# A change to a kernel

A Trainium2 kernel in Tile for eight cores. Each change is traced through the code before it is run; then its result is given, and at the end why.

## The kernel

This version passes the check below.

~~~python
import contextlib
from concourse import mybir
import concourse.bass as bass
from concourse.libnrt import PhysicalAddress, get_dma_mask_from_physical, logical_to_physical_core_id
F32 = mybir.dt.float32
BF = mybir.dt.bfloat16
I32 = mybir.dt.int32
U32 = mybir.dt.uint32
AF = mybir.ActivationFunctionType
OP = mybir.AluOpType
AX = mybir.AxisListType
ET = mybir.EngineType
EPS = 1e-5
NT = 15
PIECES = ((0, 2), (2, 4), (4, 6), (6, 7), (7, 8))
def input_shard_spec():
    return {"L0_attn_x": (("core_a", "core_b", "hbm"), None, None)}
def kernel(tc, ins, outs):
    nc = tc.nc
    x, out = ins["L0_attn_x"], outs[0]
    V, S, G, P, Y = nc.vector, nc.scalar, nc.gpsimd, nc.tensor, nc.sync
    with contextlib.ExitStack() as es:
        cpool = es.enter_context(tc.sbuf_pool(name="consts", bufs=1))
        wk = es.enter_context(tc.sbuf_pool(name="work", bufs=2))
        pp = es.enter_context(tc.psum_pool(name="ps", bufs=1))
        dr = es.enter_context(tc.tile_pool(name="dr", bufs=1, space=bass.MemoryType.DRAM))
        man = es.enter_context(contextlib.ExitStack())
        man.enter_context(tc.manual_schedule(engines={ET.PE, ET.Activation, ET.Pool}))
        def C(shape, dt, name):
            return cpool.tile(shape, dt, name=name)
        NB = {"mm": 3, "la": 2, "st": 2, "o": 1}
        def PS(tag):
            return pp.tile([128, 512], F32, name=tag, tag=tag, bufs=NB[tag])
        X = C([128, 8, 256], BF, "X")
        vn = C([4, 128], BF, "vn")
        vr = C([10, 128], BF, "vr")
        cwn = C([6, 512], BF, "cwn")
        Wdn = C([8, 256], BF, "Wdn")
        Wn = C([128, 10, 256], BF, "Wn")
        Won = C([128, 2, 512], BF, "Won")
        fW = C([128, 16, 256], BF, "fW")
        fb = C([1, 8, 256], BF, "fb")
        h8 = C([128, 3, 8], BF, "h8")
        sg = C([8, 256], BF, "sg")
        ipw = ins["L0_attn_in_proj_w"]
        def rows_of(name):
            return ins[name][:].rearrange("(a p) -> a p", p=128)
        Y.dma_start(out=X[:, 0:4, :], in_=x[0, :, :].rearrange("(t p) d -> p t d", p=128))
        Y.dma_start(out=vn[0:2, :], in_=rows_of("L0_attn_norm_w"))
        Y.dma_start(out=vn[2:4, :], in_=rows_of("L0_attn_norm_b"))
        Y.dma_start(out=X[:, 4:8, :], in_=x[1, :, :].rearrange("(t p) d -> p t d", p=128))
        S.dma_start(out=Wn[:, 4:10, :], in_=ipw[512:1280, :].rearrange("(t p) d -> p t d", p=128))
        S.dma_start(out=h8[:, 1, :], in_=ins["L0_attn_A_log"][:].partition_broadcast(128))
        Y.dma_start(out=cwn[:], in_=ins["L0_attn_conv_w"][:, :].rearrange("(a p) k -> a (p k)", p=128))
        Y.dma_start(out=vr[0:6, :], in_=rows_of("L0_attn_conv_b"))
        Y.dma_start(out=vr[6:10, :], in_=rows_of("L0_attn_rms_w"))
        Y.dma_start(out=Wn[:, 0:4, :], in_=ipw[0:512, :].rearrange("(t p) d -> p t d", p=128))
        Y.dma_start(out=Won[:], in_=ins["L0_attn_out_proj_w"][:, :].rearrange("(t p) c -> p t c", p=128))
        Y.dma_start(out=fW[:], in_=ins["L0_ffn_W"][:, :, :].rearrange("e (k p) n -> p (e k) n", p=128))
        Y.dma_start(out=fb[:], in_=ins["L0_ffn_b"][:, :].rearrange("(o e) n -> o e n", o=1))
        idb = C([128, 128], BF, "idb")
        G.memset(idb[:], 1.0)
        G.affine_select(out=idb[:], in_=idb[:], compare_op=OP.is_equal, fill=0.0, base=0, pattern=[[-1, 128]], channel_multiplier=1)
        G.dma_start(out=Wdn[:], in_=ipw[1280:1288, :])
        G.dma_start(out=sg[:], in_=ins["L0_ffn_tile_sigs"][:, :])
        G.dma_start(out=h8[:, 0, :], in_=ins["L0_attn_dt_bias"][:].partition_broadcast(128))
        G.dma_start(out=h8[:, 2, :], in_=ins["L0_attn_D"][:].partition_broadcast(128))
        onf = C([128, 128], F32, "onf")
        G.memset(onf[:], 1.0)
        onb = C([128, 128], BF, "onb")
        G.memset(onb[:], 1.0)
        zero = C([128, 256], BF, "zero")
        G.memset(zero[:], 0.0)
        U = C([128, 128], F32, "U")
        G.affine_select(out=U[:], in_=onf[:], compare_op=OP.is_ge, fill=0.0, base=0, pattern=[[1, 128]], channel_multiplier=-1)
        SL = C([128, 128], F32, "SL")
        G.affine_select(out=SL[:], in_=onf[:], compare_op=OP.is_gt, fill=0.0, base=0, pattern=[[-1, 128]], channel_multiplier=1)
        SLb = C([128, 128], BF, "SLb")
        G.affine_select(out=SLb[:], in_=onb[:], compare_op=OP.is_gt, fill=0.0, base=0, pattern=[[-1, 128]], channel_multiplier=1)
        SUb = C([128, 128], BF, "SUb")
        G.affine_select(out=SUb[:], in_=onb[:], compare_op=OP.is_gt, fill=0.0, base=0, pattern=[[1, 128]], channel_multiplier=-1)
        PRE = C([128, 12, 516], BF, "PRE")
        G.memset(PRE[:, :, 0:3], 0.0)
        thr = C([128, 8, 8], F32, "thr")
        G.iota(thr[:], pattern=[[0, 8], [128, 8]], base=0, channel_multiplier=0, allow_small_or_imprecise_dtypes=True)
        before = C([128, 8, 8], F32, "before")
        G.memset(before[:], 128.0)
        G.affine_select(out=before[:], in_=before[:], compare_op=OP.is_gt, fill=0.0, base=0, pattern=[[1, 8], [-1, 8]], channel_multiplier=0)
        slot = C([128, NT, 8], F32, "slot")
        G.iota(slot[:], pattern=[[128, NT], [0, 8]], base=0, channel_multiplier=0, allow_small_or_imprecise_dtypes=True)
        tie = C([128, 64], F32, "tie")
        G.iota(tie[:].rearrange("p (t e) -> p t e", e=8), pattern=[[0, 8], [-1, 8]], base=8, channel_multiplier=0, allow_small_or_imprecise_dtypes=True)
        eps = C([128, 1], F32, "eps")
        G.memset(eps[:], EPS)
        U8 = C([128, 128, 8], BF, "U8")
        G.affine_select(out=U8[:], in_=onb[:, 0:1].unsqueeze(2).to_broadcast([128, 128, 8]), compare_op=OP.is_ge, fill=0.0, base=0, pattern=[[1, 128], [0, 8]], channel_multiplier=-1)
        wl = C([128, 3, 64], F32, "wl")
        G.memset(wl[:], 0.0)
        onr = C([128, 1], BF, "onr")
        G.memset(onr[:], 1.0 / 512)
        eA = C([128, 8], F32, "eA")
        S.activation(eA[:], h8[:, 1, :], AF.Exp)
        warm = C([128, 1], F32, "warm")
        S.activation(warm[:], onf[:, 0:1], AF.Sqrt)
        hot = C([128, 512], BF, "hot")
        V.memset(hot[:], 0.0)
        def heat(n):
            for _ in range(n):
                ph = PS("o")
                P.matmul(ph[:], lhsT=hot[:, 0:128], rhs=hot[:], start=True, stop=True)
        def tr(dst, srcs):
            pt = PS("mm")
            ptb = pt[:].bitcast(BF).rearrange("p (k c) -> p k c", k=2)
            for i, src in enumerate(srcs):
                for k in range(2):
                    P.transpose(ptb[:, k, i * 128:(i + 1) * 128], src(k), idb[:])
            S.activation(dst, ptb[:, :, 0:128 * len(srcs)], AF.Copy)
        WT = C([128, 2, 1280], BF, "WT")
        WdT = C([128, 2, 8], BF, "WdT")
        xT = C([128, 2, 1024], BF, "xT")
        def wtr(c0, n):
            tr(WT[:, :, 128 * c0:128 * (c0 + n)], [lambda k, c=c: Wn[:, c, 128 * k:128 * k + 128] for c in range(c0, c0 + n)])
        mv = C([128, 8, 2], F32, "mv")
        st = C([128, 8, 6], F32, "st")
        rr = C([128, 2, 8], F32, "rr")
        rv = C([128, 2, 8], F32, "rv")
        XH = C([128, 8, 256], BF, "XH")
        XN = C([128, 8, 256], BF, "XN")
        xnT = C([128, 2, 1024], BF, "xnT")
        def stats(b):
            tb = slice(4 * b, 4 * b + 4)
            for t in range(4 * b, 4 * b + 4):
                V.bn_stats(out=st[:, t, :], in_=X[:, t, :])
            for t in range(4 * b, 4 * b + 4):
                V.bn_aggr(out=mv[:, t, :], in_=st[:, t, :])
            V.tensor_scalar(rr[:, 0, tb], mv[:, tb, 1], EPS, None, OP.add)
            V.scalar_tensor_tensor(out=rr[:, 1, tb], in0=rr[:, 0, tb], scalar=EPS, in1=mv[:, tb, 1], op0=OP.mult, op1=OP.add)
        def norm(b):
            tb = slice(4 * b, 4 * b + 4)
            S.activation(rv[:, :, tb], rr[:, :, tb], AF.Sqrt)
            V.reciprocal(out=rv[:, :, tb], in_=rv[:, :, tb])
            for t in range(4 * b, 4 * b + 4):
                V.tensor_scalar(XH[:, t, :], X[:, t, :], mv[:, t, 0:1], rv[:, 1, t:t + 1], OP.subtract, OP.mult)
        def flip(b):
            pt = PS("mm")
            ptb = pt[:].bitcast(BF).rearrange("p (k c) -> p k c", k=2)
            for i in range(4):
                for k in range(2):
                    P.transpose(ptb[:, k, i * 128:(i + 1) * 128], XH[:, 4 * b + i, k * 128:(k + 1) * 128], idb[:])
            for k in range(2):
                V.tensor_scalar(xnT[:, k, 512 * b:512 * b + 512], ptb[:, k, :], nw[:, k:k + 1], nb[:, k:k + 1], OP.mult, OP.add)
        def pre(b, cts, eng):
            for ct in cts:
                pq = PS("mm")
                for k in range(2):
                    P.matmul(pq[:], lhsT=WT[:, k, 512 + 128 * ct:640 + 128 * ct], rhs=xnT[:, k, 512 * b:512 * b + 512], start=k == 0, stop=k == 1)
                if eng is S:
                    S.activation(PRE[:, 6 * b + ct, 3:515], pq[:], AF.Copy)
                else:
                    V.tensor_copy(out=PRE[:, 6 * b + ct, 3:515], in_=pq[:])
        def xtr(b):
            tr(xT[:, :, 512 * b:512 * b + 512], [lambda k, t=t: X[:, t, 128 * k:128 * k + 128] for t in range(4 * b, 4 * b + 4)])
        heat(5)
        stats(0)
        norm(0)
        wtr(8, 2)
        heat(2)
        vec = C([128, 40], F32, "vec")
        nw, nb, cb, rw, cwv = vec[:, 0:2], vec[:, 2:4], vec[:, 4:10], vec[:, 10:14], vec[:, 14:38]
        pvn = PS("la")
        pvnb = pvn[:].bitcast(BF)
        P.transpose(pvnb[:, 0:4], vn[:], idb[:4, :4])
        V.tensor_copy(out=vec[:, 0:4], in_=pvnb[:, 0:4])
        flip(0)
        wtr(4, 4)
        stats(1)
        norm(1)
        S.activation(warm[:], onf[:, 0:1], AF.Softplus)
        sa = C([8, 256], F32, "sa")
        sn = C([8, 256], F32, "sn")
        sm = C([8, 1], F32, "sm")
        sp = C([8, 256], BF, "sp")
        V.tensor_scalar(sa[:], sg[:], 0.0, None, OP.is_gt)
        V.scalar_tensor_tensor(out=sn[:], in0=sg[:], scalar=0.0, in1=sa[:], op0=OP.is_lt, op1=OP.subtract)
        V.reduce_sum(out=sm[:], in_=sn[:], axis=AX.X)
        V.tensor_scalar(sm[:], sm[:], 1.0 / 256, None, OP.mult)
        V.tensor_scalar(sp[:], sn[:], sm[:], -1.0, OP.subtract, OP.mult)
        pre(0, (4, 5), S)
        xtr(0)
        pv = PS("la")
        pvb = pv[:].bitcast(BF)
        cw3 = cwn[:].rearrange("a (p k) -> a p k", k=4)
        for k in range(4):
            P.transpose(pvb[:, 14 + 6 * k:20 + 6 * k], cw3[:, :, k], idb[:6, :6])
        P.transpose(pvb[:, 4:14], vr[:], idb[:10, :10])
        for k in range(2):
            P.transpose(pvb[:, 64 + 8 * k:72 + 8 * k], Wdn[:, 128 * k:128 * k + 128], idb[:8, :8])
            P.transpose(pvb[:, 80 + 8 * k:88 + 8 * k], sp[:, 128 * k:128 * k + 128], idb[:8, :8])
        V.tensor_copy(out=vec[:, 4:38], in_=pvb[:, 4:38])
        sT = C([128, 2, 8], BF, "sT")
        V.tensor_copy(out=sT[:], in_=pvb[:, 80:96].rearrange("p (k c) -> p k c", k=2))
        V.tensor_copy(out=WdT[:], in_=pvb[:, 64:80].rearrange("p (k c) -> p k c", k=2))
        dg = C([128, 6, 4, 128], BF, "dg")
        cwv3 = cwv.rearrange("p (k c) -> p c k", c=6)
        for ct in (4, 5, 0, 1, 2, 3):
            G.affine_select(out=dg[:, ct, :, :], in_=cwv3[:, ct, :].unsqueeze(2).to_broadcast([128, 4, 128]), compare_op=OP.is_equal, fill=0.0, base=0, pattern=[[0, 4], [-1, 128]], channel_multiplier=1)
        flip(1)
        xtr(1)
        pd = PS("la")
        for t in range(8):
            for k in range(2):
                P.matmul(pd[:, 8 * t:8 * t + 8], lhsT=xnT[:, k, 128 * t:128 * t + 128], rhs=WdT[:, k, :], start=k == 0, stop=k == 1)
        dv = C([128, 64], F32, "dv")
        V.tensor_tensor(out=dv[:].rearrange("p (t h) -> p t h", h=8), in0=pd[:, 0:64].rearrange("p (t h) -> p t h", h=8), in1=h8[:, 0, :].unsqueeze(1).to_broadcast([128, 8, 8]), op=OP.add)
        dt = C([128, 64], F32, "dt")
        S.activation(dt[:], dv[:], AF.Softplus)
        S.activation(warm[:], onf[:, 0:1], AF.Exp)
        a = C([128, 64], F32, "a")
        V.scalar_tensor_tensor(out=a[:].rearrange("p (t h) -> p t h", h=8), in0=dt[:].rearrange("p (t h) -> p t h", h=8), scalar=-1.0, in1=eA[:].unsqueeze(1).to_broadcast([128, 8, 8]), op0=OP.mult, op1=OP.mult)
        ab = C([128, 64], BF, "ab")
        V.tensor_copy(out=ab[:], in_=a[:])
        psc = PS("st")
        for t in range(8):
            for k in range(2):
                P.matmul(psc[:, 8 * t:8 * t + 8], lhsT=xT[:, k, 128 * t:128 * t + 128], rhs=sT[:, k, :], start=k == 0, stop=k == 1)
        pre(0, (0, 1, 2, 3), S)
        sc3 = psc[:, 0:64].rearrange("p (t e) -> p t e", e=8)
        mx = C([128, 8], F32, "mx")
        V.reduce_max(out=mx[:], in_=sc3, axis=AX.X)
        eq = C([128, 64], F32, "eq")
        eq3 = eq[:].rearrange("p (t e) -> p t e", e=8)
        V.tensor_tensor(out=eq3, in0=sc3, in1=mx[:].unsqueeze(2).to_broadcast([128, 8, 8]), op=OP.is_equal)
        V.tensor_tensor(out=eq[:], in0=eq[:], in1=tie[:], op=OP.mult)
        mx2 = C([128, 8], F32, "mx2")
        V.reduce_max(out=mx2[:], in_=eq3, axis=AX.X)
        mask = C([128, 64], BF, "mask")
        V.tensor_tensor(out=mask[:].rearrange("p (t e) -> p t e", e=8), in0=eq3, in1=mx2[:].unsqueeze(2).to_broadcast([128, 8, 8]), op=OP.is_equal)
        pp0 = PS("st")
        P.matmul(pp0[:, 0:64], lhsT=SUb[:], rhs=mask[:], start=True, stop=False, skip_group_check=True)
        for d in range(1, 8):
            P.matmul(pp0[:, 8 * d:64], lhsT=onb[:], rhs=mask[:, 0:64 - 8 * d], start=False, stop=d == 7, skip_group_check=True)
        for t in range(8):
            P.matmul(pp0[:, 64:72], lhsT=onb[:], rhs=mask[:, 8 * t:8 * t + 8], start=t == 0, stop=t == 7)
        g64 = C([128, 8, 8], F32, "g64")
        ntl = C([128, 8], F32, "ntl")
        V.tensor_tensor(out=g64[:], in0=pp0[:, 64:72].unsqueeze(2).to_broadcast([128, 8, 8]), in1=thr[:], op=OP.is_gt)
        V.reduce_sum(out=ntl[:], in_=g64[:], axis=AX.X)
        bas = C([128, 8], F32, "bas")
        V.tensor_tensor(out=g64[:], in0=ntl[:].unsqueeze(1).to_broadcast([128, 8, 8]), in1=before[:], op=OP.mult)
        V.reduce_sum(out=bas[:], in_=g64[:], axis=AX.X)
        ps8 = C([128, 8, 8], F32, "ps8")
        V.tensor_tensor(out=ps8[:], in0=pp0[:, 0:64].rearrange("p (t e) -> p t e", e=8), in1=bas[:].unsqueeze(1).to_broadcast([128, 8, 8]), op=OP.add)
        V.tensor_tensor(out=ps8[:], in0=ps8[:], in1=mask[:].rearrange("p (t e) -> p t e", e=8), op=OP.mult)
        posi = C([128, 8], U32, "posi")
        pos = C([128, 8], F32, "pos")
        V.reduce_sum(out=pos[:], in_=ps8[:], axis=AX.X)
        V.tensor_copy(out=posi[:], in_=pos[:])
        for t in range(8):
            V.tensor_scalar(XN[:, t, :], X[:, t, :], mv[:, t, 0:1], rv[:, 0, t:t + 1], OP.subtract, OP.mult)
        xg = dr.tile([NT * 128, 256], BF, name="xg")
        og = dr.tile([NT * 128, 256], BF, name="og")
        xgT = C([128, 2, NT * 128], BF, "xgT")
        xgs = C([128, NT, 256], BF, "xgs")
        sync = mybir.DependencyInfo(mybir.DependencyClass.Sync, mybir.DependencyReason.DATA)
        clear = Y.dma_start(out=xg[:].rearrange("(j p) d -> p j d", p=128), in_=zero[:].unsqueeze(1).to_broadcast([128, NT, 256])).ins
        puts = []
        for t in range(8):
            put = G.indirect_dma_start(out=xg[:], out_offset=bass.IndirectOffsetOnAxis(ap=posi[:, t:t + 1], axis=0), in_=XN[:, t, :], in_offset=None).ins
            for other in puts:
                tc.declare_no_dep(put, other, reason="distinct rows")
            if puts:
                tc.add_manual_dep(put, clear.name, sync, reason="rows cleared first")
            puts.append(put)
        get = Y.dma_start(out=xgs[:], in_=xg[:].rearrange("(j p) d -> p j d", p=128)).ins
        for put in puts:
            tc.add_manual_dep(get, put.name, sync, reason="all rows placed")
        Lb = C([128, 8, 8, 128], BF, "Lb")
        def decay(t):
            Ua = wk.tile([128, 128, 8], BF, name="Ua")
            V.tensor_tensor(out=Ua[:], in0=ab[:, 8 * t:8 * t + 8].unsqueeze(1).to_broadcast([128, 128, 8]), in1=U8[:], op=OP.mult)
            for hh in range(2):
                pl = PS("la")
                P.matmul(pl[:], lhsT=SLb[:], rhs=Ua[:, :, 4 * hh:4 * hh + 4].rearrange("p l h -> p h l"), start=True, stop=True)
                S.activation(Lb[:, t, 4 * hh:4 * hh + 4, :], pl[:].rearrange("p (h l) -> p h l", h=4), AF.Exp)
        order = [(4,), (5,), (0,), (1,), (2,), (3,)]
        for t in range(2):
            decay(t)
            pre(1, order[t], V)
        pa = PS("o")
        P.matmul(pa[:, 0:64], lhsT=SL[:], rhs=a[:], start=True, stop=True)
        P.matmul(pa[:, 64:128], lhsT=onf[:], rhs=a[:], start=True, stop=True)
        P.matmul(pa[0:64, 128:256], lhsT=a[:], rhs=U[:], start=True, stop=True)
        Eac = C([64, 128], BF, "Eac")
        S.activation(Eac[:], pa[0:64, 128:256], AF.Exp)
        dE = dr.tile([64, 128], BF, name="dE")
        Y.dma_start(out=dE[:], in_=Eac[:])
        Eb = C([128, 6, 8, 128], BF, "Eb")
        for b in range(2):
            Y.dma_start(out=Eb[:, 3 * b:3 * b + 3, :, :], in_=dE[32 * b + 8:32 * b + 32, :].partition_broadcast(128))
        tot = C([128, 64], F32, "tot")
        V.tensor_copy(out=tot[:], in_=pa[:, 64:128])
        V.tensor_copy(out=wl[:, 0, :], in_=pa[:, 0:64])
        V.tensor_tensor(out=wl[:, 1, 0:56], in0=wl[:, 0, 0:56], in1=tot[:, 8:64], op=OP.add)
        V.tensor_tensor(out=wl[:, 2, 0:48], in0=wl[:, 1, 0:48], in1=tot[:, 16:64], op=OP.add)
        wd = C([128, 3, 64], BF, "wd")
        S.activation(wd[:], wl[:], AF.Exp)
        for t in range(2, 8):
            decay(t)
            if t < 6:
                pre(1, order[t], V)
        wtr(0, 4)
        WoT = C([128, 4, 256], BF, "WoT")
        pt = PS("mm")
        ptb = pt[:].bitcast(BF).rearrange("p (c e) -> p c e", c=4)
        for ct in range(4):
            for e in range(2):
                P.transpose(ptb[:, ct, e * 128:(e + 1) * 128], Won[:, e, ct * 128:(ct + 1) * 128], idb[:])
        for ct in range(4):
            V.tensor_scalar(WoT[:, ct, :], ptb[:, ct, :], rw[:, ct:ct + 1], None, OP.mult)
        ends = C([128, 8], F32, "ends")
        V.scalar_tensor_tensor(out=ends[:], in0=ntl[:], scalar=128.0, in1=bas[:], op0=OP.mult, op1=OP.add)
        gs = C([128, NT, 8], F32, "gs")
        V.tensor_tensor(out=gs[:], in0=slot[:], in1=ends[:].unsqueeze(1).to_broadcast([128, NT, 8]), op=OP.is_ge)
        eid = C([128, NT], F32, "eid")
        V.reduce_sum(out=eid[:], in_=gs[:], axis=AX.X)
        eidi = C([128, NT], I32, "eidi")
        V.tensor_scalar(eidi[:], eid[:], 7.0, None, OP.min)
        xB = C([128, 6, 1024], BF, "xB")
        zT = C([128, 4, 1024], BF, "zT")
        dD = C([128, 4, 128], BF, "dD")
        Dc = C([128, 4], F32, "Dc")
        G.tensor_copy(out=Dc[0:64, :], in_=h8[0:64, 2, 0:8:2])
        G.tensor_copy(out=Dc[64:128, :], in_=h8[64:128, 2, 1:8:2])
        G.affine_select(out=dD[:], in_=Dc[:].unsqueeze(2).to_broadcast([128, 4, 128]), compare_op=OP.is_equal, fill=0.0, base=0, pattern=[[0, 4], [-1, 128]], channel_multiplier=1)
        def conv(b, cts):
            tb = slice(512 * b, 512 * b + 512)
            for ct in cts:
                pq = PS("mm")
                for k in range(4):
                    P.matmul(pq[:], lhsT=dg[:, ct, k, :], rhs=PRE[:, 6 * b + ct, k:k + 512], start=k == 0, stop=k == 3)
                S.activation(xB[:, ct, tb], pq[:], AF.Silu, bias=cb[:, ct:ct + 1])
        XS = C([128, 8, 640], BF, "XS")
        prev = C([128, 6, 512], BF, "prev")
        Q = XH
        gg = xT[:].rearrange("p k (t d) -> p (k t) d", d=256)
        def masks(t):
            ts_ = slice(128 * t, 128 * t + 128)
            pcb = PS("st")
            P.matmul(pcb[:, 0:128], lhsT=xB[:, 4, ts_], rhs=xB[:, 5, ts_], start=True, stop=True)
            CB = wk.tile([128, 128], BF, name="CB")
            V.tensor_tensor(out=CB[:], in0=pcb[:, 0:128], in1=U[:], op=OP.mult)
            V.tensor_tensor(out=Lb[:, t, :, :], in0=Lb[:, t, :, :], in1=CB[:].unsqueeze(1).to_broadcast([128, 8, 128]), op=OP.mult)
            if t % 4:
                E = Eb[:, 3 * (t // 4) + t % 4 - 1, :, :]
                V.tensor_tensor(out=E, in0=E, in1=xB[:, 5, ts_].unsqueeze(1).to_broadcast([128, 8, 128]), op=OP.mult)
        def rows(t):
            ts_ = slice(128 * t, 128 * t + 128)
            pt = PS("la")
            ptb = pt[:].bitcast(BF)
            nct = 5 if t % 4 < 3 else 4
            for ct in range(nct):
                P.transpose(ptb[:, 128 * ct:128 * ct + 128], xB[:, ct, ts_], idb[:])
            V.tensor_tensor(out=XS[:, t, 0:512].rearrange("p (d h) -> p d h", h=8), in0=ptb[:, 0:512].rearrange("p (h d) -> p d h", h=8), in1=dt[:, 8 * t:8 * t + 8].unsqueeze(1).to_broadcast([128, 64, 8]), op=OP.mult)
            if nct == 5:
                S.activation(XS[:, t, 512:640], ptb[:, 512:640], AF.Copy)
        def states(b, z):
            pst = PS("o")
            for c in range(z):
                t = 4 * b + c
                xd = wk.tile([128, 512], BF, name="xd", bufs=3)
                V.tensor_tensor(out=xd[:].rearrange("p (d h) -> p d h", h=8), in0=XS[:, t, 0:512].rearrange("p (d h) -> p d h", h=8), in1=wd[:, z - c - 1, 8 * t:8 * t + 8].unsqueeze(1).to_broadcast([128, 64, 8]), op=OP.mult)
                P.matmul(pst[:], lhsT=XS[:, t, 512:640], rhs=xd[:], start=c == 0, stop=c == z - 1)
            S.activation(prev[:, 3 * b + z - 1, :], pst[:], AF.Copy)
        ygs = {}
        def head(t):
            c = t % 4
            ts_ = slice(128 * t, 128 * t + 128)
            py = PS("la")
            for h in range(8):
                ct, ph = h // 2, 64 * (h % 2)
                o = py[ph:ph + 64, 128 * ct:128 * ct + 128]
                P.matmul(o, lhsT=XS[:, t, h:512:8], rhs=Lb[:, t, h, :], start=(h < 2), stop=False, tile_position=(0, ph), skip_group_check=True)
            if c:
                for h in range(8):
                    ct, ph = h // 2, 64 * (h % 2)
                    o = py[ph:ph + 64, 128 * ct:128 * ct + 128]
                    P.matmul(o, lhsT=prev[:, 3 * (t // 4) + c - 1, h:512:8], rhs=Eb[:, 3 * (t // 4) + c - 1, h, :], start=False, stop=False, tile_position=(0, ph), skip_group_check=True)
            for ct in range(4):
                P.matmul(py[:, 128 * ct:128 * ct + 128], lhsT=dD[:, ct, :], rhs=xB[:, ct, ts_], start=False, stop=ct == 3, skip_group_check=True)
            yg = wk.tile([128, 4, 128], BF, name="yg")
            V.tensor_tensor(out=yg[:], in0=py[:].rearrange("p (a l) -> p a l", a=4), in1=zT[:, :, ts_], op=OP.mult)
            ysq = wk.tile([128, 4, 128], BF, name="ysq")
            S.activation(ysq[:], yg[:], AF.Square)
            ygs[t] = yg, ysq
        OUTs = [C([128, p1 - p0, 256], BF, f"OUT{i}") for i, (p0, p1) in enumerate(PIECES)]
        every = [C([128, 7, p1 - p0, 256], BF, f"every{i}") for i, (p0, p1) in enumerate(PIECES)]
        piece_of = {t: (i, t - p0) for i, (p0, p1) in enumerate(PIECES) for t in range(p0, p1)}
        pos_ = {}
        def tail(t):
            yg, ysq = ygs[t]
            po = PS("mm")
            for ct in range(4):
                P.matmul(po[:, 0:256], lhsT=yg[:, ct, :], rhs=WoT[:, ct, :], start=ct == 0, stop=ct == 3)
            for ct in range(4):
                P.matmul(po[:, 256:257], lhsT=ysq[:, ct, :], rhs=onr[:], start=ct == 0, stop=ct == 3)
            ms = wk.tile([128, 1], F32, name="ms")
            S.activation(ms[:], po[:, 256:257], AF.Sqrt, bias=eps[:])
            V.reciprocal(out=ms[:], in_=ms[:])
            pos_[t] = po, ms
        def final(t):
            i, j = piece_of[t]
            po, ms = pos_[t]
            o = OUTs[i][:, j, :]
            s2 = wk.tile([128, 256], BF, name="s2")
            V.scalar_tensor_tensor(out=s2[:], in0=po[:, 0:256], scalar=ms[:], in1=gg[:, t, :], op0=OP.mult, op1=OP.mult)
            V.tensor_tensor(out=o, in0=s2[:], in1=Q[:, t, :], op=OP.add)
        go = xgs
        fW4 = fW[:].rearrange("p (e k) n -> p e k n", k=2)
        def sorted_rows(j0):
            n = min(4, NT - j0)
            pt = PS("mm")
            ptb = pt[:].bitcast(BF).rearrange("p (k c) -> p k c", k=2)
            for j in range(n):
                for k in range(2):
                    P.transpose(ptb[:, k, j * 128:(j + 1) * 128], xgs[:, j0 + j, k * 128:(k + 1) * 128], idb[:])
            S.activation(xgT[:, :, 128 * j0:128 * (j0 + n)], ptb[:, :, 0:128 * n], AF.Copy)
        def ffn(j0):
            n = min(2, NT - j0)
            pf = PS("mm")
            for j in range(j0, j0 + n):
                o = pf[:, 256 * (j - j0):256 * (j - j0) + 256]
                e = P.value_load(eidi[0:1, j:j + 1], min_val=0, max_val=7)
                P.matmul(o, lhsT=onb[0:1, :], rhs=fb[:, bass.ds(e, 1), :], start=True, stop=False)
                for k in range(2):
                    P.matmul(o, lhsT=xgT[:, k, 128 * j:128 * j + 128], rhs=fW4[:, bass.ds(e, 1), k, :], start=False, stop=k == 1)
            S.activation(go[:, j0:j0 + n, :], pf[:, 0:256 * n].rearrange("p (j d) -> p j d", d=256), AF.Silu)
        def unload(j0, j1):
            Y.dma_start(out=og[128 * j0:128 * j1, :].rearrange("(j p) d -> p j d", p=128), in_=go[:, j0:j1, :])
        def unsort():
            for t in range(8):
                G.indirect_dma_start(out=gg[:, t, :], out_offset=None, in_=og[:], in_offset=bass.IndirectOffsetOnAxis(ap=posi[:, t:t + 1], axis=0))
        def gate(t, E):
            E.tensor_tensor(out=Q[:, t, :], in0=XN[:, t, :], in1=gg[:, t, :], op=OP.mult)
            E.tensor_tensor(out=Q[:, t, :], in0=Q[:, t, :], in1=X[:, t, :], op=OP.add)
        def zed1(b, ct):
            tb = slice(512 * b, 512 * b + 512)
            pq = PS("mm")
            for k in range(2):
                P.matmul(pq[:], lhsT=WT[:, k, 128 * ct:128 + 128 * ct], rhs=xnT[:, k, tb], start=k == 0, stop=k == 1)
            S.activation(zT[:, ct, tb], pq[:], AF.Silu)
        conv(0, (4, 5, 0))
        masks(0)
        conv(0, (1,))
        masks(1)
        sorted_rows(0)
        conv(0, (2,))
        masks(2)
        ffn(0)
        conv(0, (3,))
        masks(3)
        ffn(2)
        sorted_rows(4)
        conv(1, (4,))
        ffn(4)
        rows(0)
        conv(1, (5,))
        ffn(6)
        sorted_rows(8)
        unload(0, 8)
        rows(1)
        conv(1, (0,))
        ffn(8)
        rows(2)
        conv(1, (1,))
        ffn(10)
        sorted_rows(12)
        unload(8, 12)
        rows(3)
        conv(1, (2,))
        ffn(12)
        states(0, 1)
        conv(1, (3,))
        ffn(14)
        unload(12, 15)
        unsort()
        states(0, 2)
        zed1(0, 0)
        zed1(0, 1)
        masks(4)
        states(0, 3)
        zed1(0, 2)
        rows(4)
        zed1(0, 3)
        masks(5)
        rows(5)
        zed1(1, 0)
        rows(6)
        zed1(1, 1)
        masks(6)
        rows(7)
        zed1(1, 2)
        zed1(1, 3)
        masks(7)
        head(0)
        states(1, 1)
        head(1)
        tail(0)
        gate(0, V)
        final(0)
        states(1, 2)
        head(2)
        tail(1)
        gate(1, V)
        final(1)
        man.close()
        cc = es.enter_context(tc.collective(replica_groups=[list(range(8))], shared_outs=[e[:] for e in every], sems=len(PIECES)))
        def send(i):
            for arm in tc.SwitchCoreId([ET.Pool]):
                rank = arm.logical % 8
                phys = [logical_to_physical_core_id(arm.logical - rank + r, arm.node_id_4, trn_type="TRN2") for r in range(8)]
                masks_ = [get_dma_mask_from_physical(p, phys[0]) for p in phys]
                if rank:
                    to = PhysicalAddress.from_phys(phys[0], node_id=arm.node_id_4)
                    cc.remote_dma(every[i][:, rank - 1, :, :].rearrange("p t d -> p (t d)"), OUTs[i][:].rearrange("p t d -> p (t d)"), remote_sem=cc.sems[i], pid=to.pnc, routing_id=arm.pa.rid, dma_engine_mask=masks_[rank])
                else:
                    if i == 0:
                        cc.wait_entry_barrier(synchronizes=[every[0][:]])
                    cc.wait_inc(cc.sems[i], sum(bin(m).count("1") for m in masks_[1:]), acquire=[every[i][:]])
        def store(i):
            p0, p1 = PIECES[i]
            b, c0 = p0 // 4, p0 % 4
            for arm in tc.SwitchCoreId([ET.SP]):
                if arm.logical % 8 == 0:
                    o = out.rearrange("(r b) (t p) d -> b p r t d", b=2, p=128)[b]
                    Y.dma_start(out=o[:, 0, c0:c0 + p1 - p0, :], in_=OUTs[i][:])
                    for t in range(p1 - p0):
                        Y.dma_start(out=o[:, 1:8, c0 + t, :], in_=every[i][:, :, t, :])
        send(0)
        states(1, 3)
        head(3)
        tail(2)
        gate(2, V)
        final(2)
        head(4)
        tail(3)
        gate(3, V)
        final(3)
        send(1)
        head(5)
        tail(4)
        gate(4, V)
        final(4)
        head(6)
        tail(5)
        gate(5, V)
        final(5)
        send(2)
        head(7)
        tail(6)
        gate(6, V)
        final(6)
        send(3)
        tail(7)
        gate(7, V)
        final(7)
        send(4)
        for i in range(len(PIECES)):
            store(i)
~~~

## The check

Each version is built for the chip and then run in the instruction-level simulator with its race detector on. The run must end, and the outputs must be finite and agree with the reference within bounds. A version can fail by a data race, a semaphore race, a deadlock, NaN or inf, wrong values, a read of memory that it has not written, or a refusal by the build. The simulator fills memory that was never written with NaN and refuses most reads of bytes that still belong to an earlier tile. Tile gives a tile its slot at its first write; tiles of one tag take their slots in the order in which the code first writes them, while other ready work may be reordered; a deadlock over slots is found when the kernel is built.

## Change 1, to the kernel above

~~~diff
--- before.py
+++ after.py
@@ -25,7 +25,7 @@
         pp = es.enter_context(tc.psum_pool(name="ps", bufs=1))
         dr = es.enter_context(tc.tile_pool(name="dr", bufs=1, space=bass.MemoryType.DRAM))
         man = es.enter_context(contextlib.ExitStack())
-        man.enter_context(tc.manual_schedule(engines={ET.PE, ET.Activation, ET.Pool}))
+        man.enter_context(tc.manual_schedule(engines={ET.PE, ET.Activation, ET.Pool, ET.DVE}))
         def C(shape, dt, name):
             return cpool.tile(shape, dt, name=name)
         NB = {"mm": 3, "la": 2, "st": 2, "o": 1}
@@ -45,32 +45,53 @@
         ipw = ins["L0_attn_in_proj_w"]
         def rows_of(name):
             return ins[name][:].rearrange("(a p) -> a p", p=128)
-        Y.dma_start(out=X[:, 0:4, :], in_=x[0, :, :].rearrange("(t p) d -> p t d", p=128))
-        Y.dma_start(out=vn[0:2, :], in_=rows_of("L0_attn_norm_w"))
-        Y.dma_start(out=vn[2:4, :], in_=rows_of("L0_attn_norm_b"))
+        for t0 in (0, 2):
+            Y.dma_start(out=X[:, t0:t0 + 2, :], in_=x[0, 128 * t0:128 * t0 + 256, :].rearrange("(t p) d -> p t d", p=128))
+        S.dma_start(out=h8[:, 1, :], in_=ins["L0_attn_A_log"][:].partition_broadcast(128))
         Y.dma_start(out=X[:, 4:8, :], in_=x[1, :, :].rearrange("(t p) d -> p t d", p=128))
-        S.dma_start(out=Wn[:, 4:10, :], in_=ipw[512:1280, :].rearrange("(t p) d -> p t d", p=128))
-        S.dma_start(out=h8[:, 1, :], in_=ins["L0_attn_A_log"][:].partition_broadcast(128))
+        S.dma_start(out=Wn[:, 8:10, :], in_=ipw[1024:1280, :].rearrange("(t p) d -> p t d", p=128))
+        Y.dma_start(out=Wn[:, 4:8, :], in_=ipw[512:1024, :].rearrange("(t p) d -> p t d", p=128))
         Y.dma_start(out=cwn[:], in_=ins["L0_attn_conv_w"][:, :].rearrange("(a p) k -> a (p k)", p=128))
         Y.dma_start(out=vr[0:6, :], in_=rows_of("L0_attn_conv_b"))
         Y.dma_start(out=vr[6:10, :], in_=rows_of("L0_attn_rms_w"))
-        Y.dma_start(out=Wn[:, 0:4, :], in_=ipw[0:512, :].rearrange("(t p) d -> p t d", p=128))
-        Y.dma_start(out=Won[:], in_=ins["L0_attn_out_proj_w"][:, :].rearrange("(t p) c -> p t c", p=128))
-        Y.dma_start(out=fW[:], in_=ins["L0_ffn_W"][:, :, :].rearrange("e (k p) n -> p (e k) n", p=128))
-        Y.dma_start(out=fb[:], in_=ins["L0_ffn_b"][:, :].rearrange("(o e) n -> o e n", o=1))
         idb = C([128, 128], BF, "idb")
         G.memset(idb[:], 1.0)
         G.affine_select(out=idb[:], in_=idb[:], compare_op=OP.is_equal, fill=0.0, base=0, pattern=[[-1, 128]], channel_multiplier=1)
+        G.dma_start(out=sg[:], in_=ins["L0_ffn_tile_sigs"][:, :])
+        G.dma_start(out=vn[0:2, :], in_=rows_of("L0_attn_norm_w"))
+        G.dma_start(out=vn[2:4, :], in_=rows_of("L0_attn_norm_b"))
         G.dma_start(out=Wdn[:], in_=ipw[1280:1288, :])
-        G.dma_start(out=sg[:], in_=ins["L0_ffn_tile_sigs"][:, :])
         G.dma_start(out=h8[:, 0, :], in_=ins["L0_attn_dt_bias"][:].partition_broadcast(128))
-        G.dma_start(out=h8[:, 2, :], in_=ins["L0_attn_D"][:].partition_broadcast(128))
         onf = C([128, 128], F32, "onf")
         G.memset(onf[:], 1.0)
         onb = C([128, 128], BF, "onb")
         G.memset(onb[:], 1.0)
         zero = C([128, 256], BF, "zero")
         G.memset(zero[:], 0.0)
+        eps = C([128, 1], F32, "eps")
+        G.memset(eps[:], EPS)
+        PRE = C([128, 12, 516], BF, "PRE")
+        G.memset(PRE[:, :, 0:3], 0.0)
+        xg = dr.tile([NT * 128, 256], BF, name="xg")
+        og = dr.tile([NT * 128, 256], BF, name="og")
+        clear = Y.dma_start(out=xg[:].rearrange("(j p) d -> p j d", p=128), in_=zero[:].unsqueeze(1).to_broadcast([128, NT, 256])).ins
+        Y.dma_start(out=Wn[:, 0:4, :], in_=ipw[0:512, :].rearrange("(t p) d -> p t d", p=128))
+        Y.dma_start(out=Won[:], in_=ins["L0_attn_out_proj_w"][:, :].rearrange("(t p) c -> p t c", p=128))
+        Y.dma_start(out=fW[:], in_=ins["L0_ffn_W"][:, :, :].rearrange("e (k p) n -> p (e k) n", p=128))
+        Y.dma_start(out=fb[:], in_=ins["L0_ffn_b"][:, :].rearrange("(o e) n -> o e n", o=1))
+        Y.dma_start(out=h8[:, 2, :], in_=ins["L0_attn_D"][:].partition_broadcast(128))
+        sa = C([8, 256], F32, "sa")
+        sn = C([8, 256], F32, "sn")
+        sm = C([8, 1], F32, "sm")
+        sp = C([8, 256], BF, "sp")
+        def sig_a():
+            G.tensor_scalar(sa[:], sg[:], 0.0, None, OP.is_lt)
+            G.tensor_scalar(sn[:], sg[:], 0.0, None, OP.is_gt)
+            G.tensor_tensor(out=sn[:], in0=sn[:], in1=sa[:], op=OP.subtract)
+        def sig_b():
+            S.activation(sa[:], sn[:], AF.Copy, scale=1.0 / 256, accum_out=sm[:])
+        def sig_c():
+            G.tensor_scalar(sp[:], sn[:], sm[:], None, OP.subtract)
         U = C([128, 128], F32, "U")
         G.affine_select(out=U[:], in_=onf[:], compare_op=OP.is_ge, fill=0.0, base=0, pattern=[[1, 128]], channel_multiplier=-1)
         SL = C([128, 128], F32, "SL")
@@ -79,8 +100,7 @@
         G.affine_select(out=SLb[:], in_=onb[:], compare_op=OP.is_gt, fill=0.0, base=0, pattern=[[-1, 128]], channel_multiplier=1)
         SUb = C([128, 128], BF, "SUb")
         G.affine_select(out=SUb[:], in_=onb[:], compare_op=OP.is_gt, fill=0.0, base=0, pattern=[[1, 128]], channel_multiplier=-1)
-        PRE = C([128, 12, 516], BF, "PRE")
-        G.memset(PRE[:, :, 0:3], 0.0)
+        sig_a()
         thr = C([128, 8, 8], F32, "thr")
         G.iota(thr[:], pattern=[[0, 8], [128, 8]], base=0, channel_multiplier=0, allow_small_or_imprecise_dtypes=True)
         before = C([128, 8, 8], F32, "before")
@@ -90,10 +110,7 @@
         G.iota(slot[:], pattern=[[128, NT], [0, 8]], base=0, channel_multiplier=0, allow_small_or_imprecise_dtypes=True)
         tie = C([128, 64], F32, "tie")
         G.iota(tie[:].rearrange("p (t e) -> p t e", e=8), pattern=[[0, 8], [-1, 8]], base=8, channel_multiplier=0, allow_small_or_imprecise_dtypes=True)
-        eps = C([128, 1], F32, "eps")
-        G.memset(eps[:], EPS)
         U8 = C([128, 128, 8], BF, "U8")
-        G.affine_select(out=U8[:], in_=onb[:, 0:1].unsqueeze(2).to_broadcast([128, 128, 8]), compare_op=OP.is_ge, fill=0.0, base=0, pattern=[[1, 128], [0, 8]], channel_multiplier=-1)
         wl = C([128, 3, 64], F32, "wl")
         G.memset(wl[:], 0.0)
         onr = C([128, 1], BF, "onr")
@@ -101,15 +118,15 @@
         eA = C([128, 8], F32, "eA")
         S.activation(eA[:], h8[:, 1, :], AF.Exp)
         warm = C([128, 1], F32, "warm")
-        S.activation(warm[:], onf[:, 0:1], AF.Sqrt)
+        S.activation(warm[:], eA[:, 0:1], AF.Sqrt)
         hot = C([128, 512], BF, "hot")
         V.memset(hot[:], 0.0)
         def heat(n):
             for _ in range(n):
                 ph = PS("o")
                 P.matmul(ph[:], lhsT=hot[:, 0:128], rhs=hot[:], start=True, stop=True)
-        def tr(dst, srcs):
-            pt = PS("mm")
+        def tr(dst, srcs, tag="mm"):
+            pt = PS(tag)
             ptb = pt[:].bitcast(BF).rearrange("p (k c) -> p k c", k=2)
             for i, src in enumerate(srcs):
                 for k in range(2):
@@ -127,26 +144,32 @@
         XH = C([128, 8, 256], BF, "XH")
         XN = C([128, 8, 256], BF, "XN")
         xnT = C([128, 2, 1024], BF, "xnT")
-        def stats(b):
+        def bn(t):
+            V.bn_stats(out=st[:, t, :], in_=X[:, t, :])
+        def var(b):
             tb = slice(4 * b, 4 * b + 4)
-            for t in range(4 * b, 4 * b + 4):
-                V.bn_stats(out=st[:, t, :], in_=X[:, t, :])
             for t in range(4 * b, 4 * b + 4):
                 V.bn_aggr(out=mv[:, t, :], in_=st[:, t, :])
             V.tensor_scalar(rr[:, 0, tb], mv[:, tb, 1], EPS, None, OP.add)
             V.scalar_tensor_tensor(out=rr[:, 1, tb], in0=rr[:, 0, tb], scalar=EPS, in1=mv[:, tb, 1], op0=OP.mult, op1=OP.add)
-        def norm(b):
+        def root(b):
             tb = slice(4 * b, 4 * b + 4)
             S.activation(rv[:, :, tb], rr[:, :, tb], AF.Sqrt)
+        def inv(b):
+            tb = slice(4 * b, 4 * b + 4)
             V.reciprocal(out=rv[:, :, tb], in_=rv[:, :, tb])
-            for t in range(4 * b, 4 * b + 4):
-                V.tensor_scalar(XH[:, t, :], X[:, t, :], mv[:, t, 0:1], rv[:, 1, t:t + 1], OP.subtract, OP.mult)
+        def xh(t):
+            V.tensor_scalar(XH[:, t, :], X[:, t, :], mv[:, t, 0:1], rv[:, 1, t:t + 1], OP.subtract, OP.mult)
+        def xn(t):
+            G.tensor_scalar(XN[:, t, :], X[:, t, :], mv[:, t, 0:1], rv[:, 0, t:t + 1], OP.subtract, OP.mult)
         def flip(b):
             pt = PS("mm")
             ptb = pt[:].bitcast(BF).rearrange("p (k c) -> p k c", k=2)
             for i in range(4):
                 for k in range(2):
                     P.transpose(ptb[:, k, i * 128:(i + 1) * 128], XH[:, 4 * b + i, k * 128:(k + 1) * 128], idb[:])
+            return ptb
+        def affine(b, ptb):
             for k in range(2):
                 V.tensor_scalar(xnT[:, k, 512 * b:512 * b + 512], ptb[:, k, :], nw[:, k:k + 1], nb[:, k:k + 1], OP.mult, OP.add)
         def pre(b, cts, eng):
@@ -159,34 +182,41 @@
                 else:
                     V.tensor_copy(out=PRE[:, 6 * b + ct, 3:515], in_=pq[:])
         def xtr(b):
-            tr(xT[:, :, 512 * b:512 * b + 512], [lambda k, t=t: X[:, t, 128 * k:128 * k + 128] for t in range(4 * b, 4 * b + 4)])
+            tr(xT[:, :, 512 * b:512 * b + 512], [lambda k, t=t: X[:, t, 128 * k:128 * k + 128] for t in range(4 * b, 4 * b + 4)], "st")
         heat(5)
-        stats(0)
-        norm(0)
+        for t in range(4):
+            bn(t)
+        var(0)
+        root(0)
+        xtr(0)
+        sig_b()
+        sig_c()
+        G.affine_select(out=U8[:], in_=onb[:, 0:1].unsqueeze(2).to_broadcast([128, 128, 8]), compare_op=OP.is_ge, fill=0.0, base=0, pattern=[[1, 128], [0, 8]], channel_multiplier=-1)
         wtr(8, 2)
-        heat(2)
+        bn(4)
+        inv(0)
+        for t in range(4):
+            xh(t)
         vec = C([128, 40], F32, "vec")
         nw, nb, cb, rw, cwv = vec[:, 0:2], vec[:, 2:4], vec[:, 4:10], vec[:, 10:14], vec[:, 14:38]
         pvn = PS("la")
         pvnb = pvn[:].bitcast(BF)
         P.transpose(pvnb[:, 0:4], vn[:], idb[:4, :4])
         V.tensor_copy(out=vec[:, 0:4], in_=pvnb[:, 0:4])
-        flip(0)
+        xtr(1)
         wtr(4, 4)
-        stats(1)
-        norm(1)
+        f0 = flip(0)
+        bn(5)
+        bn(6)
+        affine(0, f0)
+        bn(7)
+        var(1)
+        for t in range(4):
+            xn(t)
+        pre(0, (4, 5), S)
+        root(1)
         S.activation(warm[:], onf[:, 0:1], AF.Softplus)
-        sa = C([8, 256], F32, "sa")
-        sn = C([8, 256], F32, "sn")
-        sm = C([8, 1], F32, "sm")
-        sp = C([8, 256], BF, "sp")
-        V.tensor_scalar(sa[:], sg[:], 0.0, None, OP.is_gt)
-        V.scalar_tensor_tensor(out=sn[:], in0=sg[:], scalar=0.0, in1=sa[:], op0=OP.is_lt, op1=OP.subtract)
-        V.reduce_sum(out=sm[:], in_=sn[:], axis=AX.X)
-        V.tensor_scalar(sm[:], sm[:], 1.0 / 256, None, OP.mult)
-        V.tensor_scalar(sp[:], sn[:], sm[:], -1.0, OP.subtract, OP.mult)
-        pre(0, (4, 5), S)
-        xtr(0)
+        inv(1)
         pv = PS("la")
         pvb = pv[:].bitcast(BF)
         cw3 = cwn[:].rearrange("a (p k) -> a p k", k=4)
@@ -196,73 +226,87 @@
         for k in range(2):
             P.transpose(pvb[:, 64 + 8 * k:72 + 8 * k], Wdn[:, 128 * k:128 * k + 128], idb[:8, :8])
             P.transpose(pvb[:, 80 + 8 * k:88 + 8 * k], sp[:, 128 * k:128 * k + 128], idb[:8, :8])
-        V.tensor_copy(out=vec[:, 4:38], in_=pvb[:, 4:38])
         sT = C([128, 2, 8], BF, "sT")
         V.tensor_copy(out=sT[:], in_=pvb[:, 80:96].rearrange("p (k c) -> p k c", k=2))
+        for t in range(4, 8):
+            xh(t)
+            xn(t)
         V.tensor_copy(out=WdT[:], in_=pvb[:, 64:80].rearrange("p (k c) -> p k c", k=2))
-        dg = C([128, 6, 4, 128], BF, "dg")
-        cwv3 = cwv.rearrange("p (k c) -> p c k", c=6)
-        for ct in (4, 5, 0, 1, 2, 3):
-            G.affine_select(out=dg[:, ct, :, :], in_=cwv3[:, ct, :].unsqueeze(2).to_broadcast([128, 4, 128]), compare_op=OP.is_equal, fill=0.0, base=0, pattern=[[0, 4], [-1, 128]], channel_multiplier=1)
-        flip(1)
-        xtr(1)
-        pd = PS("la")
-        for t in range(8):
-            for k in range(2):
-                P.matmul(pd[:, 8 * t:8 * t + 8], lhsT=xnT[:, k, 128 * t:128 * t + 128], rhs=WdT[:, k, :], start=k == 0, stop=k == 1)
-        dv = C([128, 64], F32, "dv")
-        V.tensor_tensor(out=dv[:].rearrange("p (t h) -> p t h", h=8), in0=pd[:, 0:64].rearrange("p (t h) -> p t h", h=8), in1=h8[:, 0, :].unsqueeze(1).to_broadcast([128, 8, 8]), op=OP.add)
-        dt = C([128, 64], F32, "dt")
-        S.activation(dt[:], dv[:], AF.Softplus)
-        S.activation(warm[:], onf[:, 0:1], AF.Exp)
-        a = C([128, 64], F32, "a")
-        V.scalar_tensor_tensor(out=a[:].rearrange("p (t h) -> p t h", h=8), in0=dt[:].rearrange("p (t h) -> p t h", h=8), scalar=-1.0, in1=eA[:].unsqueeze(1).to_broadcast([128, 8, 8]), op0=OP.mult, op1=OP.mult)
-        ab = C([128, 64], BF, "ab")
-        V.tensor_copy(out=ab[:], in_=a[:])
         psc = PS("st")
         for t in range(8):
             for k in range(2):
                 P.matmul(psc[:, 8 * t:8 * t + 8], lhsT=xT[:, k, 128 * t:128 * t + 128], rhs=sT[:, k, :], start=k == 0, stop=k == 1)
-        pre(0, (0, 1, 2, 3), S)
+        pre(0, (0, 1), S)
+        f1 = flip(1)
+        pre(0, (2,), S)
         sc3 = psc[:, 0:64].rearrange("p (t e) -> p t e", e=8)
         mx = C([128, 8], F32, "mx")
-        V.reduce_max(out=mx[:], in_=sc3, axis=AX.X)
         eq = C([128, 64], F32, "eq")
         eq3 = eq[:].rearrange("p (t e) -> p t e", e=8)
+        mx2 = C([128, 8], F32, "mx2")
+        mask = C([128, 64], BF, "mask")
+        V.reduce_max(out=mx[:], in_=sc3, axis=AX.X)
+        V.tensor_copy(out=vec[:, 4:38], in_=pvb[:, 4:38])
         V.tensor_tensor(out=eq3, in0=sc3, in1=mx[:].unsqueeze(2).to_broadcast([128, 8, 8]), op=OP.is_equal)
         V.tensor_tensor(out=eq[:], in0=eq[:], in1=tie[:], op=OP.mult)
-        mx2 = C([128, 8], F32, "mx2")
         V.reduce_max(out=mx2[:], in_=eq3, axis=AX.X)
-        mask = C([128, 64], BF, "mask")
         V.tensor_tensor(out=mask[:].rearrange("p (t e) -> p t e", e=8), in0=eq3, in1=mx2[:].unsqueeze(2).to_broadcast([128, 8, 8]), op=OP.is_equal)
+        affine(1, f1)
         pp0 = PS("st")
         P.matmul(pp0[:, 0:64], lhsT=SUb[:], rhs=mask[:], start=True, stop=False, skip_group_check=True)
         for d in range(1, 8):
             P.matmul(pp0[:, 8 * d:64], lhsT=onb[:], rhs=mask[:, 0:64 - 8 * d], start=False, stop=d == 7, skip_group_check=True)
         for t in range(8):
             P.matmul(pp0[:, 64:72], lhsT=onb[:], rhs=mask[:, 8 * t:8 * t + 8], start=t == 0, stop=t == 7)
+        pd = PS("la")
+        for t in range(8):
+            for k in range(2):
+                P.matmul(pd[:, 8 * t:8 * t + 8], lhsT=xnT[:, k, 128 * t:128 * t + 128], rhs=WdT[:, k, :], start=k == 0, stop=k == 1)
+        pre(0, (3,), S)
         g64 = C([128, 8, 8], F32, "g64")
         ntl = C([128, 8], F32, "ntl")
+        bas = C([128, 8], F32, "bas")
+        ps8 = C([128, 8, 8], F32, "ps8")
+        posi = C([128, 8], U32, "posi")
+        pos = C([128, 8], F32, "pos")
+        dv = C([128, 64], F32, "dv")
+        dt = C([128, 64], F32, "dt")
+        a = C([128, 64], F32, "a")
+        ab = C([128, 64], BF, "ab")
         V.tensor_tensor(out=g64[:], in0=pp0[:, 64:72].unsqueeze(2).to_broadcast([128, 8, 8]), in1=thr[:], op=OP.is_gt)
+        V.tensor_tensor(out=dv[:].rearrange("p (t h) -> p t h", h=8), in0=pd[:, 0:64].rearrange("p (t h) -> p t h", h=8), in1=h8[:, 0, :].unsqueeze(1).to_broadcast([128, 8, 8]), op=OP.add)
         V.reduce_sum(out=ntl[:], in_=g64[:], axis=AX.X)
-        bas = C([128, 8], F32, "bas")
+        S.activation(dt[:], dv[:], AF.Softplus)
+        S.activation(warm[:], onf[:, 0:1], AF.Exp)
         V.tensor_tensor(out=g64[:], in0=ntl[:].unsqueeze(1).to_broadcast([128, 8, 8]), in1=before[:], op=OP.mult)
         V.reduce_sum(out=bas[:], in_=g64[:], axis=AX.X)
-        ps8 = C([128, 8, 8], F32, "ps8")
+        V.scalar_tensor_tensor(out=a[:].rearrange("p (t h) -> p t h", h=8), in0=dt[:].rearrange("p (t h) -> p t h", h=8), scalar=-1.0, in1=eA[:].unsqueeze(1).to_broadcast([128, 8, 8]), op0=OP.mult, op1=OP.mult)
         V.tensor_tensor(out=ps8[:], in0=pp0[:, 0:64].rearrange("p (t e) -> p t e", e=8), in1=bas[:].unsqueeze(1).to_broadcast([128, 8, 8]), op=OP.add)
+        V.tensor_copy(out=ab[:], in_=a[:])
         V.tensor_tensor(out=ps8[:], in0=ps8[:], in1=mask[:].rearrange("p (t e) -> p t e", e=8), op=OP.mult)
-        posi = C([128, 8], U32, "posi")
-        pos = C([128, 8], F32, "pos")
+        Lb = C([128, 8, 8, 128], BF, "Lb")
+        Uas = {}
+        def spread(t):
+            Uas[t] = wk.tile([128, 128, 8], BF, name="Ua")
+            V.tensor_tensor(out=Uas[t][:], in0=ab[:, 8 * t:8 * t + 8].unsqueeze(1).to_broadcast([128, 128, 8]), in1=U8[:], op=OP.mult)
+        def decay(t):
+            for hh in range(2):
+                pl = PS("la")
+                P.matmul(pl[:], lhsT=SLb[:], rhs=Uas[t][:, :, 4 * hh:4 * hh + 4].rearrange("p l h -> p h l"), start=True, stop=True)
+                S.activation(Lb[:, t, 4 * hh:4 * hh + 4, :], pl[:].rearrange("p (h l) -> p h l", h=4), AF.Exp)
+        spread(0)
         V.reduce_sum(out=pos[:], in_=ps8[:], axis=AX.X)
+        spread(1)
         V.tensor_copy(out=posi[:], in_=pos[:])
-        for t in range(8):
-            V.tensor_scalar(XN[:, t, :], X[:, t, :], mv[:, t, 0:1], rv[:, 0, t:t + 1], OP.subtract, OP.mult)
-        xg = dr.tile([NT * 128, 256], BF, name="xg")
-        og = dr.tile([NT * 128, 256], BF, name="og")
+        dg = C([128, 6, 4, 128], BF, "dg")
+        cwv3 = cwv.rearrange("p (k c) -> p c k", c=6)
+        def diag(ct):
+            G.affine_select(out=dg[:, ct, :, :], in_=cwv3[:, ct, :].unsqueeze(2).to_broadcast([128, 4, 128]), compare_op=OP.is_equal, fill=0.0, base=0, pattern=[[0, 4], [-1, 128]], channel_multiplier=1)
+        diag(4)
+        diag(5)
         xgT = C([128, 2, NT * 128], BF, "xgT")
         xgs = C([128, NT, 256], BF, "xgs")
         sync = mybir.DependencyInfo(mybir.DependencyClass.Sync, mybir.DependencyReason.DATA)
-        clear = Y.dma_start(out=xg[:].rearrange("(j p) d -> p j d", p=128), in_=zero[:].unsqueeze(1).to_broadcast([128, NT, 256])).ins
         puts = []
         for t in range(8):
             put = G.indirect_dma_start(out=xg[:], out_offset=bass.IndirectOffsetOnAxis(ap=posi[:, t:t + 1], axis=0), in_=XN[:, t, :], in_offset=None).ins
@@ -274,40 +318,42 @@
         get = Y.dma_start(out=xgs[:], in_=xg[:].rearrange("(j p) d -> p j d", p=128)).ins
         for put in puts:
             tc.add_manual_dep(get, put.name, sync, reason="all rows placed")
-        Lb = C([128, 8, 8, 128], BF, "Lb")
-        def decay(t):
-            Ua = wk.tile([128, 128, 8], BF, name="Ua")
-            V.tensor_tensor(out=Ua[:], in0=ab[:, 8 * t:8 * t + 8].unsqueeze(1).to_broadcast([128, 128, 8]), in1=U8[:], op=OP.mult)
-            for hh in range(2):
-                pl = PS("la")
-                P.matmul(pl[:], lhsT=SLb[:], rhs=Ua[:, :, 4 * hh:4 * hh + 4].rearrange("p l h -> p h l"), start=True, stop=True)
-                S.activation(Lb[:, t, 4 * hh:4 * hh + 4, :], pl[:].rearrange("p (h l) -> p h l", h=4), AF.Exp)
+        for ct in range(4):
+            diag(ct)
         order = [(4,), (5,), (0,), (1,), (2,), (3,)]
-        for t in range(2):
-            decay(t)
-            pre(1, order[t], V)
         pa = PS("o")
-        P.matmul(pa[:, 0:64], lhsT=SL[:], rhs=a[:], start=True, stop=True)
-        P.matmul(pa[:, 64:128], lhsT=onf[:], rhs=a[:], start=True, stop=True)
-        P.matmul(pa[0:64, 128:256], lhsT=a[:], rhs=U[:], start=True, stop=True)
         Eac = C([64, 128], BF, "Eac")
-        S.activation(Eac[:], pa[0:64, 128:256], AF.Exp)
         dE = dr.tile([64, 128], BF, name="dE")
-        Y.dma_start(out=dE[:], in_=Eac[:])
         Eb = C([128, 6, 8, 128], BF, "Eb")
-        for b in range(2):
-            Y.dma_start(out=Eb[:, 3 * b:3 * b + 3, :, :], in_=dE[32 * b + 8:32 * b + 32, :].partition_broadcast(128))
         tot = C([128, 64], F32, "tot")
-        V.tensor_copy(out=tot[:], in_=pa[:, 64:128])
-        V.tensor_copy(out=wl[:, 0, :], in_=pa[:, 0:64])
-        V.tensor_tensor(out=wl[:, 1, 0:56], in0=wl[:, 0, 0:56], in1=tot[:, 8:64], op=OP.add)
-        V.tensor_tensor(out=wl[:, 2, 0:48], in0=wl[:, 1, 0:48], in1=tot[:, 16:64], op=OP.add)
         wd = C([128, 3, 64], BF, "wd")
-        S.activation(wd[:], wl[:], AF.Exp)
-        for t in range(2, 8):
+        for t in range(8):
             decay(t)
             if t < 6:
                 pre(1, order[t], V)
+            if t < 6:
+                spread(t + 2)
+            if t == 0:
+                P.matmul(pa[:, 0:64], lhsT=SL[:], rhs=a[:], start=True, stop=True)
+                P.matmul(pa[:, 64:128], lhsT=onf[:], rhs=a[:], start=True, stop=True)
+                P.matmul(pa[0:64, 128:256], lhsT=a[:], rhs=U[:], start=True, stop=True)
+            if t == 1:
+                S.activation(Eac[:], pa[0:64, 128:256], AF.Exp)
+                Y.dma_start(out=dE[:], in_=Eac[:])
+                for b in range(2):
+                    Y.dma_start(out=Eb[:, 3 * b:3 * b + 3, :, :], in_=dE[32 * b + 8:32 * b + 32, :].partition_broadcast(128))
+            if t == 2:
+                V.tensor_copy(out=tot[:], in_=pa[:, 64:128])
+                V.tensor_copy(out=wl[:, 0, :], in_=pa[:, 0:64])
+            if t == 3:
+                V.tensor_tensor(out=wl[:, 1, 0:56], in0=wl[:, 0, 0:56], in1=tot[:, 8:64], op=OP.add)
+            if t == 4:
+                V.tensor_tensor(out=wl[:, 2, 0:48], in0=wl[:, 1, 0:48], in1=tot[:, 16:64], op=OP.add)
+        S.activation(wd[:], wl[:], AF.Exp)
+        man2 = es.enter_context(contextlib.ExitStack())
+        man.close()
+        man = man2
+        man.enter_context(tc.manual_schedule(engines={ET.PE, ET.Activation, ET.Pool}))
         wtr(0, 4)
         WoT = C([128, 4, 256], BF, "WoT")
         pt = PS("mm")
~~~

### Trace

**Step 1. Hunks in order.**
- Manual schedule gains `ET.DVE`, so DVE now keeps code order.
- Loads are regrouped: `X[:, 0:4]` in two pieces, `Wn[:, 4:10]` in two, `vn` moved to the Pool queue, `h8[:, 2, :]` to SP. `eps`, `PRE` memset, `xg`, `og` and `clear` come earlier.
- Sign work moves to `sig_a/b/c` on Pool and ACT (`sa`, `sn`, `sm`, `sp`).
- `U8`'s select moves later; `warm` reads `eA`; `tr` gains a tag, and `xtr` uses "st".
- `stats`/`norm` split into `bn`, `var`, `root`, `inv`, `xh`; the DVE loop over `XN` becomes `xn` on Pool; `flip` splits off `affine`; `heat(2)` goes.
- Routing and dt work are interleaved; `vec[:, 4:38]` is copied later.
- `decay` splits into `spread` and `decay`; `diag` is split around the puts; one loop over t = 0..7 holds the `pa` work.
- The manual region closes and a second opens without DVE.

**Step 2. Load coverage.** `t0` takes 0 and 2: rows 0:256 into `X[:, 0:2]`, rows 256:512 into `X[:, 2:4]`. `Wn` is covered as 8:10 (rows 1024:1280), 4:8 (512:1024) and 0:4 (0:512). Every slice of the old version is still written. `clear` reads `zero`, whose memset stands above it. Does `h8[:, 2, :]` on SP become a cast? The Trainium skill ties casts to the GpSimd queue. The sibling line `S.dma_start(out=h8[:, 1, :], ...)` loads A_log into the same BF tile on a hardware queue, but D's own dtype line is not printed, so this stays a small doubt rather than a finding.

**Step 3. Signs.** Old: `sn` = (sg<0) − (sg>0), then `sp` = (sn − mean)·(−1), which is sign − mean(sign). New: `sa` = (sg<0), `sn` = (sg>0) − `sa` = sign. `sig_b` sums `sn`·1/256 through `accum_out=sm[:]`, so `sm` = mean(sign), exact in fp32 as multiples of 1/256. `sig_c` gives sign − mean. The values agree. `sm` is F32 and no operand lies in PSUM, so Pool may take them. `sa` is overwritten by ACT after Pool's `tensor_tensor` read it; Tile tracks that WAR. `sp` is written before the transposes into `pvb[:, 80:96]`.

**Step 4. Normalisation order.** On DVE: bn 0..3, `var(0)`, bn(4), `inv(0)`, xh 0..3. `root(0)` is coded before `inv(0)`. `xn(0..3)` on Pool follows `inv(0)`. For b = 1: bn 4, 5, 6, 7 all precede `var(1)`, then `root(1)`, `inv(1)`, then the loop of `xh`/`xn` for 4..7, then `flip(1)`. Each `XH` row exists before its flip. `affine(0, f0)` comes after the `vec[:, 0:4]` copy, so `nw` and `nb` are ready. `xn` has two F32 pointer scalars of one dtype, and SBUF operands only. The eight `XN` rows precede the puts that read them.

**Step 5. Weights at each `pre`.** `pre(0, (4, 5))` reads `WT` columns 1024:1280, written by `wtr(8, 2)`. `pre(0, (0, 1))` reads 512:768, written by `wtr(4, 4)`. `pre(1, ...)` reads `xnT[:, :, 512:1024]`, written by `affine(1, f1)` above. Nothing is read ahead of its writer.

**Step 6. Can in-order DVE lock the PSUM slots?** A cycle would need a tile whose last reader is coded after the first write of the tile that takes its bank.
- "mm" (3): two `wtr` tiles are drained by ACT at once. `f0` is read by `affine(0)` with no other "mm" tile opened between. After `f1`, only `pre(0, (2,))` opens before `affine(1, f1)`: two live at most.
- "st" (2): xtr(0), xtr(1), `psc`, `pp0`. Each xtr tile is drained by its own `S.activation`; both `psc` readers stand before `pp0`'s matmuls; `pp0`'s last read is `ps8`.
- "la" (2): `pvn`, `pv`, `pd`, then `pl`. `pv`'s last read is the late `vec[:, 4:38]` copy, still above `pd`. `dv` reads `pd` before `decay(0)`.
- "o" (1): five heat tiles with no reader, then `pa`, last read at t == 2; next use is `states(0, 1)`.
The total is 3+2+2+1 = 8 banks, as before. The `xtr` view is [128, 2, 512] of bf16, exactly 2048 bytes, one bank.

**Step 7. "Ua", two slots.** `spread(0)` takes one, `spread(1)` the other. At t = 0: `decay(0)` frees the first, then `spread(2)`. At t = 3: `decay(3)`, then `spread(5)` in the slot of 3. At t = 5: `spread(7)` after `decay(5)`. At t = 6 and 7 only decays run. Eight spreads, eight decays, and each wait points back in the code. `U8`'s select precedes `spread(0)`.

**Step 8. Cross-engine waits.** Does Pool's in-order queue hold DVE for something that DVE has yet to produce? `sig_c` waits for `sig_b` on ACT, which waits for `sig_a` and follows `xtr(0)`; `U8` follows `sig_c`. `diag(4)` waits for the `vec` copy, which DVE issues before `posi`. `diag(0..3)` come after the puts, and `conv` reads `dg` much later. On ACT, `dt` waits for `dv`, and DVE's `a` waits for `dt`: all backward. Every dependence among PE, ACT, Pool and DVE follows code order, so no cycle forms.

**Step 9. Routing DRAM rows.** The first put conflicts with `clear` on `xg` and is tracked; the others keep `tc.add_manual_dep(put, clear.name, ...)`. `get` still has an edge from each put. Moving `clear` up removes none of these waits.

**Step 10. PSUM groups.** `pp0[:, 64:72]` starts after the 0:64 chain ends, and `pd` and `psc` hold different tiles. `pa`'s three groups each finish in one matmul, and a later `start=True` clears bits only, not data, as the Trainium skill says of the first matmul. `pa`'s readers (ACT at t = 1, DVE at t = 2) follow the three matmuls, and Tile serialises same-bank pairs of two engines within a tile.

**Step 11. `wl` and `wd`.** `wl` row 0 is written at t = 2, row 1 at t = 3 from `tot` of t = 2, row 2 at t = 4. `wd` is computed after the loop. The unwritten ends keep the zero memset.

**Step 12. The second manual region.** `man2` is opened, the old `man` closed, `man` rebound, and the later `man.close()` closes the new one. From `wtr(0, 4)` on, DVE is free as in the earlier version. How the builder joins two regions is not printed; data and slot dependences still bind across the join.

**Step 13. Weighing.** No certain fault was found. The riskiest new access is in-order DVE holding `f1` and `pv` across other PSUM work; `affine(1, f1)` coded before the third following "mm" tile, and the `vec` copy coded before `pd`, close it. Residual doubt lies in `accum_out` on ACT, Pool's `tensor_scalar` forms and the reopened region. The forecast is a pass.

Verdict before the run: it passes the check (chance of passing: 85 in 100).

### Result

The version passed the check.

## Why change 1 passed

A near version read memory that it had not written, or went out of bounds:

~~~text
concourse.bass_interp.WorkerFailure: Worker process crashed during simulation: 1 (exit code 1), 2 (exit code 1), 3 (exit code 1), 4 (exit code 1), 6 (exit code 1), 7 (exit code 1), 8 (exit code 1)
Worker 1 raised RuntimeError: Attempt to read data for sbuf tensor sm_155 (id: 25) accessed memory that's uninitialized
(The other workers' errors are in this exception's `raised`, and on stderr.)
~~~

From that version to this one:

~~~diff
--- before.py
+++ after.py
@@ -111,7 +111,5 @@
         tie = C([128, 64], F32, "tie")
         G.iota(tie[:].rearrange("p (t e) -> p t e", e=8), pattern=[[0, 8], [-1, 8]], base=8, channel_multiplier=0, allow_small_or_imprecise_dtypes=True)
-        sig_c()
         U8 = C([128, 128, 8], BF, "U8")
-        G.affine_select(out=U8[:], in_=onb[:, 0:1].unsqueeze(2).to_broadcast([128, 128, 8]), compare_op=OP.is_ge, fill=0.0, base=0, pattern=[[1, 128], [0, 8]], channel_multiplier=-1)
         wl = C([128, 3, 64], F32, "wl")
         G.memset(wl[:], 0.0)
@@ -193,4 +191,6 @@
         xtr(0)
         sig_b()
+        sig_c()
+        G.affine_select(out=U8[:], in_=onb[:, 0:1].unsqueeze(2).to_broadcast([128, 128, 8]), compare_op=OP.is_ge, fill=0.0, base=0, pattern=[[1, 128], [0, 8]], channel_multiplier=-1)
         wtr(8, 2)
         bn(4)
~~~

The easiest break was the new sign path, which runs over two engines. `sig_c()` on Pool reads `sm`, and the only writer of `sm` is `sig_b()` on ACT, through `accum_out=sm[:]`. Tile takes dependences from the code as it is traced, so a read coded ahead of its writer gets no edge to it.

The near version had `sig_c()` straight after the `tie` iota, before `sig_b()`, which stood after `xtr(0)`. Pool's `G.tensor_scalar(sp[:], sn[:], sm[:], None, OP.subtract)` therefore used `sm` before anything had filled it, and the run stopped with "sbuf tensor sm_155 ... accessed memory that's uninitialized".

This version codes `sig_b()` and then `sig_c()`, so the subtract waits for the accumulator. The `U8` select moves with it and stays ahead of its first reader, `spread(0)`.

The rule, that a producer must be coded before its reader, rests on the code and the message. The kernel before the change was protected by `V.reduce_sum(out=sm[:], ...)`, coded before the `sp` line. The other large risk, in-order DVE locking PSUM slots, is closed by `affine(1, f1)` and the `vec[:, 4:38]` copy, each coded before its bank is taken again.

The trace in hindsight. Steps 3 and 8 carry the deciding chain: `sig_a`, then `sig_b`, then `sig_c`. Step 3 shows that `sm` is filled by `accum_out=sm[:]`, and step 8 says "`sig_c` waits for `sig_b` on ACT". Step 13 ranks `f1` and `pv` as the riskiest access and lists `accum_out` only as residual doubt, while the near failure lay in the read of `sm`.

Recounted: 3+2+2+1 = 8 banks; eight spreads and eight decays over two "Ua" slots, the last spread at t = 5; at most two "mm" tiles live around `f1`.

Step 2's doubt about a cast of D, and step 12's about joining two regions, rested on lines not printed. The pass settles both for the build and the simulator, along with `accum_out` and Pool's `tensor_scalar`; chip behaviour was not run.

To carry over. When a computation is split into helper functions over several engines under a manual schedule, check at the call sites that each helper filling a tile, an `accum_out` included, is called before the helper that reads it.
